# A change to a kernel

A Trainium2 kernel in raw Bass. Each change is traced through the code before it is run; then its result is given, and at the end why.

## The inputs

From the reference program:

~~~python
kernel_name = 'mk_flamingo_gated_d1_seqx_r8_3b58e6'
~~~

The reference program's inputs, by name, type and shape:

~~~text
x: float32 [8, 128, 512]
ctx_4096: float32 [8, 128, 512]
mask_BxSxS2_bk0: bool [8, 128, 128]
g_xattn: float32 [1]
g_ffn: float32 [1]
L0_xattn_position_bias: float32 [32, 128, 128]
L0_xattn_ln_weight: float32 [512]
L0_xattn_w_q: float32 [4096, 512]
L0_xattn_w_k: float32 [4096, 512]
L0_xattn_w_v: float32 [4096, 512]
L0_xattn_w_out: float32 [512, 4096]
L0_ffn_base_W: float32 [512, 512]
L0_ffn_gate_W: float32 [28, 512]
L0_ffn_lora_A: float32 [28, 8, 512]
L0_ffn_lora_B: float32 [28, 512, 8]
~~~

## The kernel

This version passes the check below. Parts that the changes do not touch are left out, as marked.

~~~python
from contextlib import ExitStack
import concourse.bass as bass
from concourse import mybir
F32 = mybir.dt.float32
F32R = mybir.dt.float32r
U8 = mybir.dt.uint8
U32 = mybir.dt.uint32
ALU = mybir.AluOpType
ACT = mybir.ActivationFunctionType
AX = mybir.AxisListType
P = 128
B, S, D = 8, 128, 512
# ... lines 13 to 17 left out
T = B * S
C = D // P
HP = 2
NPH = H // HP
HALF = T // 2
UNITS = HP * 2
BU = B // 2
VC = B // 2
PROJ0 = 2 * UNITS + VC
BANKS = 4
WQ, WK, WV, WO = range(4)
# ... lines 29 to 33 left out
G = B // 2
WARM = 9
LG = 256
NQ = NPH - 1
PRODUCTS = 7
POSTS = 5
COPIES = 3
KPOSTS = 4
AF, SF, TF = 3, 4, 4
FORM = (C // 2) * DH
VG = 4
# ... lines 45 to 50 stand in the diff
        def sb(name, shape, dt=F32):
            return ctx.enter_context(nc.sbuf_tensor(name, shape, dt))
        def sem(name):
            return ctx.enter_context(nc.semaphore(name))
        def bank(name):
            return ctx.enter_context(nc.psum_tensor(name, [P, 512], F32))
        xt_hi, xt_lo = sb("xt_hi", [P, C, T], F32R), sb("xt_lo", [P, C, T], F32R)
        ct_hi, ct_lo = sb("ct_hi", [P, C, T], F32R), sb("ct_lo", [P, C, T], F32R)
# ... lines 59 to 62 left out
        tf_hi, tf_lo = sb("tf_hi", [P, 2, 2, HALF], F32R), sb("tf_lo", [P, 2, 2, HALF], F32R)
# ... lines 64 to 70 left out
        block_sb = sb("block_sb", [P, 2, HP * BU * S])
        k_buf = sb("k_buf", [P, 4, HALF])
# ... lines 73 to 94 left out
        blocks = [block_sb[:, t, :].rearrange("p (a n q) -> p a n q", a=NB, n=HP * BU) for t in range(2)]
        block_spill = [nc.dram_tensor(f"block_spill{t}", (P, NB, HP * BU * Q32), F32, kind="Internal").ap() for t in range(2)]
        xt_raw = attn[:, :].rearrange("p (c t) -> p c t", c=C)
        q_buf = attn[:, 0:HP * T].rearrange("p (j t) -> p j t", j=HP)
        v_sum, w_copy, t_sum = attn[:, 5 * HALF:6 * HALF], attn[:, 6 * HALF:7 * HALF], attn[:, 7 * HALF:8 * HALF]
# ... lines 100 to 104 left out
        t_raw = [comb_flat[:, 0:2 * HALF].rearrange("p (c s) -> p c s", c=2), comb_flat[:, 2 * HALF:].rearrange("p (c s) -> p c s", c=2),
                 xt_raw[:, 2:4, HALF:], xt_raw[:, 2:4, 0:HALF]]
# ... lines 107 to 111 left out
        first_raw = [block_sb[:, n, :].rearrange("p (c s) -> p c s", c=2) for n in range(2)]
        second_raw = [comb_flat[:, n * 2 * HALF:(n + 1) * 2 * HALF].rearrange("p (c s) -> p c s", c=2) for n in range(2)]
        kt_raw = [first_raw[0], second_raw[1], second_raw[0], first_raw[1]]
        def kt_form_at(s, n):
            k, t = ((0, 1), (0, 0), (1, 0), (1, 1))[n]
            return (xt_hi, xt_lo)[s][:, 2 * k:2 * k + 2, half(t)]
        R11, R21, R22, R12 = WK, WV, WQ, WO
        RING = (WK, WQ, WV, WO)
# ... lines 120 to 127 stand in the diff
        v_12 = block_sb[:, :, :].rearrange("p a (m n) -> p (a m) n", m=2)
        def w_block(slot, j, k):
            return w_raw[:, slot, :].rearrange("p (c j d) -> p c j d", c=C, j=HP)[:, 2 * k:2 * k + 2, j, :]
        def q_raw(i):
            return WK if isinstance(i, int) and i == 0 else WQ
        def s_raw(i):
            return WV if isinstance(i, int) and i == 0 else WO
        def wait_q_raw(engine, i):
# ... lines 136 to 146 left out
        xn_ps = [score_ps[0], score_ps[1], turn_ps, pv_ps]
# ... lines 148 to 153 left out
        vx_ps, vy_ps = [score_ps[0], score_ps[1], turn_ps, pv_ps], proj_ps
# ... lines 155 to 160 left out
        def v4_ps(g):
            return vy_ps if g == VG - 1 else vx_ps
        k1_ps, k4_ps, k5_ps, k6_ps, k7_ps = proj_ps[0], proj_ps[2], proj_ps[1], turn_ps, pv_ps
        p1_ps, p2_ps, p5_ps, p6_ps = proj_ps[1], proj_ps[2], proj_ps[0], proj_ps[3]
        def half(t):
            return slice(t * HALF, (t + 1) * HALF)
# ... lines 167 to 174 left out
        xt_raw_done, t_done = sem("xt_raw_done"), sem("t_done")
# ... lines 176 to 179 left out
        vw_in = {r: sem(f"vw_in{r}") for r in (R11, R12, R21, R22)}
        vf_hi, vd_lo, vp_lo, v_sums = sem("vf_hi"), sem("vd_lo"), sem("vp_lo"), sem("v_sums")
# ... lines 182 to 185 left out
        kt_done, kt_hi_done, kt_lo_done = sem("kt_done"), sem("kt_hi_done"), sem("kt_lo_done")
# ... lines 187 to 201 left out
        mask_done, comb_done, tanh_done = sem("mask_done"), sem("comb_done"), sem("tanh_done")
        proj_done, proj_copied = sem("proj_done"), sem("proj_copied")
        scores_done, biased, max_done = sem("scores_done"), sem("biased"), sem("max_done")
        exp_done, scaled, probs_done = sem("exp_done"), sem("scaled"), sem("probs_done")
        turned, turn_copied, blocks_done = sem("turned"), sem("turn_copied"), sem("blocks_done")
        block_out, block_in = ([sem(f"block_{n}{t}") for t in range(2)] for n in ("out", "in"))
        pv_done, at_hi_done, at_split = sem("pv_done"), sem("at_hi_done"), sem("at_split")
        out_done, first_share = sem("out_done"), sem("first_share")
        resid_done, shift_done = sem("resid_done"), sem("shift_done")
        xf_done, xf_turned, xf_hi_done, xf_lo_done = sem("xf_done"), sem("xf_turned"), sem("xf_hi_done"), sem("xf_lo_done")
        logits_done, gap_done, e_gap_done = sem("logits_done"), sem("gap_done"), sem("e_gap_done")
# ... lines 213 to 225 stand in the diff
        @block.sync
        def _(sp):
            def load_w(k, p):
                sp.dma_start(w_raw[:, k, :], weights[p, k] if isinstance(p, int)
                             else weights[bass.ds(p, 1), k].rearrange("a p n -> p (a n)")).then_inc(w_in[k], 16)
            def load_x(i):
                sp.dma_start(acc[:, 2 * i:2 * i + 2, :], x[2 * i:2 * i + 2].rearrange("b s d -> s b d")).then_inc(x_in[i], 16)
            def load_ctx(c, t):
                sp.dma_start(ctx_raw[c][:, half(t)], ctx_t[c][:, half(t)]).then_inc(ctx_in[t][c], 16)
# ... lines 235 to 254 left out
            def load_v_block(g, r):
                sp.dma_start(v_raw(g, r), v_weights[g, (R11, R12, R21, R22).index(r)][:, 0:2 * VN[g]]).then_inc(vw_in[r], 16)
# ... lines 257 to 260 left out
            def load_forms(i):
                sp.wait_ge(qa_lo, i * AF + AF)
                sp.wait_ge(s_step, i * SF + SF)
                load_w(WQ, i + 2)
            def store_q(i, j, t):
                to = q_spill[i + 1] if isinstance(i, int) else q_spill[bass.ds(i + 1, 1)].rearrange("a p j t -> p (a j) t")
                sp.dma_start(to[:, j, half(t)], q_buf[:, j, half(t)]).then_inc(q_stored[j, t], 16)
            def load_block(n, to, k, t):
                sp.dma_start(to, ctx_t[2 * k:2 * k + 2].rearrange("c p t -> p c t")[:, :, half(t)]).then_inc(kc_in[n], 16)
# ... lines 270 to 272 left out
            sp.wait_ge(s_step, SF)
            load_v_block(0, R11)
            sp.wait_ge(qs_lo, SF)
            load_v_block(0, R21)
# ... lines 277 to 288 left out
            sp.wait_ge(t_lo_done, TF)
            load_block(1, second_raw[0], 0, 1)
            load_block(2, second_raw[1], 1, 1)
            sp.wait_ge(proj_copied, PROJ0)
# ... lines 293 to 297 left out
            sp.wait_ge(s_step, NQ * SF)
            load_v_block(0, R22)
            sp.wait_ge(qs_lo, NQ * SF)
            load_v_block(0, R12)
            q_phase(NQ - 1)
            def store_v(g, which, buf, j, t, n):
                h0 = VPAIRS[g][0] * HP * DH + j * VN[g]
                sp.dma_start(v_spill[:, 4 * t + 2 * n:4 * t + 2 * n + 2, h0:h0 + VN[g]],
                             buf[:, 2 * n:2 * n + 2, 0:VN[g]]).then_inc(v_stored[which], 16)
            def after_lo(g, n):
                wait_v_lo(sp, g, n)
            for g in range(VG):
                after_lo(g, 3)
                load_v_block(g + 1, R12) if g < VG - 1 else load_w(WO, 0)
                after_lo(g, 4)
                load_v_block(g + 1, R21) if g < VG - 1 else load_w(WV, NPH)
                for n in range(2):
                    sp.wait_ge(v_copied, g * VCOPIES + 10 + 2 * n)
                    store_v(g, "11", v_11, 0, 0, n)
                    if n == 0:
                        after_lo(g, 5)
                        load_v_block(g + 1, R11) if g < VG - 1 else load_w(WK, 1)
                if g < VG - 1:
                    after_lo(g, 6)
                    load_v_block(g + 1, R22)
# ... lines 323 to 361 left out
            last = VG - 1
# ... lines 363 to 366 left out
            for n in range(2):
                sp.wait_ge(v_last, last * VTILES + 2 * n + 2)
                store_v(last, "22", v_w, 1, 1, n)
            sp.wait_ge(v_post, last * VPOSTS + 14)
            store_v(last, "21a", v_11, 1, 0, 0)
            send_blocks(0, 0)
            sp.wait_ge(v_post, last * VPOSTS + 16)
            store_v(last, "21b", v_11, 1, 0, 1)
# ... lines 375 to 434 left out
        def _(pool):
# ... lines 436 to 442 left out
            def rest(k, p, hi=None, lo=None):
                hi, lo = (w_hi[:, k, :], w_lo[:, k, :]) if hi is None else (hi, lo)
                pool.wait_ge(w_hi_done[k], p + 1)
                pool.tensor_tensor(lo, w_raw[:, k, :], hi.bitcast(F32), ALU.subtract).then_inc(w_lo_done[k], 1)
            def add_mask(p):
                pool.wait_ge(bias_in, (p + 1) * 16)
                for j in range(HP):
                    if isinstance(p, int) and p == 0:
                        pool.wait_ge(kt_lo_done, TF)
                    else:
                        pool.wait_ge(biased, (p - 1) * UNITS + UNITS)
                    pool.tensor_tensor(comb[:, j, :, :], mask_add[:, :, :],
                                       bias_sb[:, j:j + 1, :].to_broadcast([P, B, S]), ALU.add).then_inc(comb_done, 1)
# ... lines 456 to 459 left out
            pool.tensor_tensor(w_lo[:, WV, 0:WN // 2], w_raw[:, WV, 0:WN // 2], w_hi[:, WV, 0:WN // 2].bitcast(F32),
                               ALU.subtract).then_inc(wv_half_lo, 1)
# ... lines 462 to 465 left out
            def s_forms(i):
                s, k = [columns(w_raw, s_raw(i), n) for n in range(SF)], q_raw(i)
# ... lines 468 to 471 left out
                else:
                    pool.wait_ge(qs_hi, i * SF)
                    pool.wait_ge(qs_lo, i * SF)
                pool.tensor_tensor(s[0], w_block(k, 1, 0), w_block(k, 1, 1), ALU.add).then_inc(s_step, 1)
                pool.wait_ge(s_step, i * SF + 1)
                pool.tensor_tensor(s[1], s[0], w_block(k, 0, 0), ALU.subtract).then_inc(s_step, 1)
                pool.tensor_tensor(s[2], w_block(k, 0, 0), w_block(k, 1, 0), ALU.subtract).then_inc(s_step, 1)
                pool.wait_ge(s_step, i * SF + 2)
                pool.tensor_tensor(s[3], w_block(k, 0, 1), s[1], ALU.subtract).then_inc(s_step, 1)
            def rest_s(i, place, n):
                pool.wait_ge(qs_hi, i * SF + (place + 1))
                pool.tensor_tensor(columns(w_lo, WO, n), columns(w_raw, s_raw(i), n), columns(w_hi, WO, n).bitcast(F32),
                                   ALU.subtract).then_inc(qs_lo, 1)
# ... lines 485 to 502 left out
            pool.tensor_tensor(kt_form_at(1, 0), kt_raw[0], kt_form_at(0, 0).bitcast(F32), ALU.subtract).then_inc(kt_lo_done, 1)
            q_phase(NQ - 2)
            def rest_kt(n, place):
                pool.wait_ge(kt_hi_done, place)
                pool.tensor_tensor(kt_form_at(1, n), kt_raw[n], kt_form_at(0, n).bitcast(F32), ALU.subtract).then_inc(kt_lo_done, 1)
            def ks_forms(i):
                s = [columns(w_raw, WQ, n) for n in range(SF)]
# ... lines 510 to 514 left out
                pool.tensor_tensor(s[0], w_block(WK, 1, 0), w_block(WK, 1, 1), ALU.add).then_inc(ks_step, 1)
                pool.wait_ge(ks_step, i * SF + 1)
                pool.tensor_tensor(s[1], s[0], w_block(WK, 0, 0), ALU.subtract).then_inc(ks_step, 1)
                pool.tensor_tensor(s[2], w_block(WK, 0, 0), w_block(WK, 1, 0), ALU.subtract).then_inc(ks_step, 1)
                pool.wait_ge(ks_step, i * SF + 2)
                pool.tensor_tensor(s[3], w_block(WK, 0, 1), s[1], ALU.subtract).then_inc(ks_step, 1)
            def rest_k(i, place, slot, n, raw):
                pool.wait_ge(k_hi, i * PRODUCTS + place)
                pool.tensor_tensor(columns(w_lo, slot, n), raw, columns(w_hi, slot, n).bitcast(F32), ALU.subtract).then_inc(k_lo, 1)
# ... lines 524 to 531 left out
                rest_ka(i, 3, 2, 1, 1)
                rest_ks(i, 4, 1)
                rest_ks(i, 5, 2)
                rest_ka(i, 6, 1, 0, 1)
                rest_ks(i, 7, 3)
            def k_last_sum(i):
                pool.wait_ge(k_copied, i * COPIES + 2)
                pool.wait_ge(k_post, i * KPOSTS + 2)
# ... lines 540 to 546 stand in the diff
                pool.tensor_tensor(v_raw(g, R11), v_raw(g, R11), v_raw(g, R21), ALU.subtract).then_inc(v_sums, 1)
                pool.wait_ge(vw_in[R22], 16 * (g + 1))
                pool.wait_ge(v_sums, g * SF + 1)
                pool.tensor_tensor(v_raw(g, R21), v_raw(g, R21), v_raw(g, R22), ALU.add).then_inc(v_sums, 1)
            def v_second_sums(g):
                pool.wait_ge(v_sums, g * SF + 2)
                wait_v_lo(pool, g, 1)
                pool.tensor_tensor(v_raw(g, R21), v_raw(g, R22), v_raw(g, R11), ALU.subtract).then_inc(v_sums, 1)
                wait_v_lo(pool, g, 2)
                pool.wait_ge(v_sums, g * SF + 3)
                pool.tensor_tensor(v_raw(g, R12), v_raw(g, R12), v_raw(g, R21), ALU.subtract).then_inc(v_sums, 1)
            def v_last_sums(g):
                pool.wait_ge(v_copied, g * VCOPIES + 8)
                for m in range(VTILES):
# ... lines 561 to 578 stand in the diff
            add_mask(1)
            k_last_sum(0)
            k_forms(1)
            rest(WO, 0)
            with pool.Fori(1, LAST - 1) as a:
                pool.wait_ge(probs_done, a * UNITS + UNITS)
                add_mask(a + 1)
                k_last_sum(a)
# ... lines 587 to 589 left out
            add_mask(LAST)
# ... lines 591 to 600 left out
        def _(act):
            def lead(k, p, hi=None):
                act.wait_ge(w_in[k], (p + 1) * 16)
                act.activation(w_hi[:, k, :] if hi is None else hi, w_raw[:, k, :], ACT.Copy).then_inc(w_hi_done[k], 1)
            def copy_proj(p, n, i, dst):
                act.wait_ge(proj_done, n + 1 if isinstance(p, int) and p == 0 else v_before(p) + (n + 1))
                act.activation(dst, proj_ps[i][:, :], ACT.Copy).then_inc(proj_copied, 1)
            def q_at(u):
                return qt[:, u % HP, half(u // HP)]
            def k_at(u):
                return kt[:, u % HP, half(u // HP)]
# ... lines 612 to 615 left out
                for i in range(BU):
                    e = act.activation(probs[:, u, i, :], probs[:, u, i, :], ACT.Exp,
                                       bias=neg_max[:, u, i:i + 1], accum_out=row_sum[:, u, i:i + 1])
                e.then_inc(exp_done, 1)
            def lead_at(a, u, hi=at_hi):
                act.wait_ge(pv_done, a * UNITS + (u + 1))
                act.activation(hi[:, u % HP, half(u // HP)], pv_bank(a, u)[:, :], ACT.Copy).then_inc(at_hi_done, 1)
            def raw_xt(i):
# ... lines 624 to 629 stand in the diff
                               ACT.Copy).then_inc(xt_hi_done, 1)
            act.wait_ge(pow_const, 1)
            act.activation(warm[:, :], pow_half[:, 0, 0:1], ACT.Exp)
            def lead_ctx(c, t):
                act.wait_ge(ctx_in[t][c], 16)
                act.activation(ct_hi[:, c, half(t)], ctx_raw[c][:, half(t)], ACT.Copy).then_inc(ctx_hi_done, 1)
            act.wait_ge(wk_half_in, 16)
            act.activation(w_hi[:, WK, 0:WN // 2], w_raw[:, WK, 0:WN // 2], ACT.Copy).then_inc(wk_half_hi, 1)
# ... lines 638 to 640 left out
            act.activation(w_hi[:, WK, WN // 2:WN], w_raw[:, WK, WN // 2:WN], ACT.Copy).then_inc(w_hi_done[WK], 1)
# ... lines 642 to 648 left out
            act.activation(w_hi[:, WV, 0:WN // 2], w_raw[:, WV, 0:WN // 2], ACT.Copy).then_inc(wv_half_hi, 1)
            act.activation(w_hi[:, WV, WN // 2:WN], w_raw[:, WV, WN // 2:WN], ACT.Copy).then_inc(w_hi_done[WV], 1)
# ... lines 651 to 657 left out
            lead_xt(0)
            lead_xt(1)
            lead_xt(2)
            lead_xt(3)
            copy_proj(0, UNITS + 2, 2, v_dst(2))
            for i in range(G):
                raw_xt(i)
            copy_proj(0, UNITS + 3, 0, q_at(0))
            for i in range(G, B):
# ... lines 667 to 673 stand in the diff
            def lead_s(i, n):
# ... lines 675 to 695 stand in the diff
            def v_lead(g, n):
                done = g * VFORMS + n - 3
                if done > 0:
                    act.wait_ge(v_prod, done * VTILES)
# ... lines 700 to 707 stand in the diff
                act.activation(dst, ps[:, :], ACT.Copy).then_inc(q_copied, 1)
            def q_phase(i):
                first, last = (isinstance(i, int) and i == k for k in (0, NQ - 1))
                product(i, 1)
# ... lines 712 to 717 stand in the diff
                if first:
                    act.wait_ge(t_lo_done, 2)
                else:
                    act.wait_ge(q_post, i * POSTS)
                copy_product(i, w_copy, p5_ps)
# ... lines 723 to 745 stand in the diff
                lead_a(i + 1, 1, 0, 1)
                product(i, 4)
                lead_a(i + 1, 2, 1, 1)
                product(i, 5)
                lead_s(i + 1, 1)
                product(i, 6)
                lead_s(i + 1, 3)
                product(i, 7)
                lead_s(i + 1, 2)
# ... lines 755 to 757 left out
            lead_kt(0, 1)
            q_phase(NQ - 2)
            q_phase(NQ - 1)
            def v_copies(g, first, dst, ps):
                for m in range(VTILES):
                    act.wait_ge(v_prod, g * (VFORMS * VTILES) + {0: 0, 4: 4, 8: 8}[first] + m + 1)
                    act.activation(dst[:, m, 0:VN[g]], ps[m][:, 0:VN[g]], ACT.Copy).then_inc(v_copied, 1)
            def v_group(g):
# ... lines 766 to 768 left out
                v_copies(g, 0, v_t, vx_ps)
                v_lead(g, 3)
# ... lines 771 to 775 left out
                v_lead(g, 4)
# ... lines 777 to 781 left out
                v_copies(g, 8, v_11, vx_ps)
                v_lead(g, 5)
                v_lead(g, 6)
                if g < VG - 1:
                    for n in range(3):
                        v_lead(g + 1, n)
            for g in range(VG):
                v_group(g)
            def k_form(i, slot, n, raw):
                act.activation(columns(w_hi, slot, n), raw, ACT.Copy).then_inc(k_hi, 1)
            def lead_ka(i, n, j, k):
                k_form(i, WK, n, w_block(WK, j, k))
            def lead_ks(i, n):
                act.wait_ge(ks_step, i * SF + (n + 1))
                k_form(i, WQ, n, columns(w_raw, WQ, n))
            def lead_k(i):
# ... lines 798 to 800 left out
                else:
                    act.wait_ge(v_prod, ((VG - 1) * VFORMS + 5) * VTILES)
# ... lines 803 to 809 left out
            def k_copy(i, n, dst, ps):
                act.wait_ge(k_prod, i * PRODUCTS + n)
                act.activation(dst, ps[:, :], ACT.Copy).then_inc(k_copied, 1)
# ... lines 813 to 833 left out
            act.wait_ge(v_prod, VG * VFORMS * VTILES)
# ... lines 835 to 846 left out
            for k, loads in ((WK, NPH + 1), (WQ, NPH)):
                act.wait_ge(w_in[k], 16 * loads)
                act.activation(w_hi[:, k, :], w_raw[:, k, :], ACT.Copy).then_inc(w_hi_done[k], 1)
# ... lines 850 to 870 left out
            def lead_xf(i):
                act.wait_ge(xf_turned, i + 1)
                act.activation(xt_hi[:, :, i * P:(i + 1) * P], score_ps[i % 2][:, :].rearrange("p (c s) -> p c s", c=C),
                               ACT.Copy).then_inc(xf_hi_done, 1)
# ... lines 875 to 877 left out
            def lead_hg(n):
# ... lines 879 to 881 left out
                act.activation(hgt_hi[:, :, :, :], hgt_ps, ACT.Copy).then_inc(hg_hi_done, 1)
# ... lines 883 to 899 left out
        def _(dve):
# ... lines 901 to 905 left out
            def refine(n, at, kinds):
# ... lines 907 to 910 left out
                ordered(dve.scalar_tensor_tensor(out=r, in0=t, scalar=1.5, in1=r, op0=ALU.add, op1=ALU.mult))
            def variances(at):
                for i in range(at.start, at.stop):
                    ordered(dve.bn_aggr(mean_var[:, i, :], stats[:, i, :]))
                return dve.tensor_scalar(root_of[:, 0, at], mean_var[:, at, 1], EPS, None, ALU.add)
            def rest_ctx(c, t):
                dve.wait_ge(ctx_hi_done, t * C + c + 1)
                dve.tensor_tensor(ct_lo[:, c, half(t)], ctx_raw[c][:, half(t)], ct_hi[:, c, half(t)].bitcast(F32),
                                  ALU.subtract).then_inc(ctx_lo_done, 1)
            def rest_w(k, at, hi_done, lo_done, p=0):
                dve.wait_ge(hi_done, p + 1)
                dve.tensor_tensor(w_lo[:, k, at], w_raw[:, k, at], w_hi[:, k, at].bitcast(F32), ALU.subtract).then_inc(lo_done, 1)
# ... lines 923 to 930 left out
            def rest_xt(i, hi_done, lo_done, banks):
                dve.wait_ge(hi_done, i + 1)
                dve.tensor_tensor(xt_lo[:, :, i * P:(i + 1) * P], banks[i % len(banks)][:, :].rearrange("p (c s) -> p c s", c=C),
                                  xt_hi[:, :, i * P:(i + 1) * P].bitcast(F32), ALU.subtract).then_inc(lo_done, 1)
# ... lines 935 to 941 left out
            def x_variances(g):
# ... lines 943 to 946 left out
                dve.tensor_scalar(root_of[:, 1, at], newton[:, 1, at], EPS, None, ALU.add).then_inc(var_done, 1)
            def norm_x(g, tiles):
                def layer(i):
                    dve.tensor_scalar(acc[:, i, :], acc[:, i, :], mean_var[:, i, 0:1], root[:, 0, i:i + 1],
                                      ALU.subtract, ALU.mult).then_inc(acc_done, 1)
# ... lines 952 to 968 left out
            norm_x(0, range(G // 2))
            ordered(x_stats(3))
            x_variances(1)
            norm_x(0, range(G // 2, G))
            for i in range(G):
                rest_xt(i, xt_hi_done, xt_lo_done, xn_ps)
            refine(2, second, 2)
# ... lines 976 to 985 stand in the diff
            def rest_a(i, n, j, k):
# ... lines 987 to 1005 stand in the diff
                if j is not None and not (isinstance(i, int) and i == 0):
                    dve.wait_ge(q_stored[j, t], i * 16)
# ... lines 1008 to 1021 stand in the diff
                dve.tensor_tensor(kt_raw[into], l, r, ALU.subtract).then_inc(kt_done, 1)
            def q_phase(i):
                last = isinstance(i, int) and i == NQ - 1
                if not last:
                    rest_a(i + 1, 0, 0, 0)
                    rest_a(i + 1, 1, 0, 1)
                dve.wait_ge(q_copied, i * COPIES + 1)
                dve.wait_ge(t_lo_done, TF) if isinstance(i, int) and i == 0 else dve.wait_ge(q_post, i * POSTS)
# ... lines 1030 to 1036 stand in the diff
                post(i, 6, q_buf[:, 0, half(1)], p5_ps[:, :], t_sum, 0, 1)
                post(i, 7, v_sum, p6_ps[:, :], s_copy)
                dve.wait_ge(q_post, i * POSTS + 3)
                post(i, 4, q_buf[:, 1, half(0)], p2_ps[:, :], v_sum, 1, 0)
                dve.wait_ge(q_copied, i * COPIES + 2)
                post(i, 2, q_buf[:, 1, half(1)], w_copy, v_sum, 1, 1)
            q_phase(0)
            dve.wait_ge(mask_in, 16)
            dve.tensor_scalar(mask_add[:, :, :], mask_u8[:, :, :], 1.0, -NEG, ALU.subtract, ALU.mult).then_inc(mask_done, 1)
# ... lines 1046 to 1048 left out
            for c in range(4):
                dve.wait_ge(kc_in[c], 16)
            ctx_difference(0, 0, second_raw[0], first_raw[0])
            q_phase(NQ - 5)
            ctx_difference(1, 2, second_raw[1], second_raw[0])
            q_phase(NQ - 4)
            ctx_difference(2, 1, second_raw[1], first_raw[0])
            q_phase(NQ - 3)
# ... lines 1057 to 1062 stand in the diff
                    dve.wait_ge(kt_lo_done, 2)
                dve.tensor_tensor(kt_form_at(1, n), kt_raw[n], kt_form_at(0, n).bitcast(F32), ALU.subtract).then_inc(kt_lo_done, 1)
            def v_add(g, k, m, dst, ps, add, after):
                dve.wait_ge(v_prod, g * (VFORMS * VTILES) + k * VTILES + m + 1)
                if after:
                    dve.wait_ge(v_post, g * VPOSTS + after)
                dve.tensor_tensor(dst[:, m, 0:VN[g]], ps[m][:, 0:VN[g]], add[:, m, 0:VN[g]], ALU.add).then_inc(v_post, 1)
# ... lines 1070 to 1082 stand in the diff
                for m in range(VTILES):
                    v_add(g, 5, m, v_t, vy_ps, v_t, 2 * m + 2)
                dve.wait_ge(v_stored["11"], 32 * g + 32)
                if g < VG - 1:
                    for m in range(VTILES):
                        v_21(g, m)
            for g in range(VG):
                v_group(g)
            def add_bias(a, u):
# ... lines 1092 to 1096 left out
                dve.tensor_tensor(probs[:, u, :, :], score_banks[u][:, :].rearrange("p (b s) -> p b s", b=BU),
                                  comb[:, j, t * BU:(t + 1) * BU, :], ALU.add).then_inc(biased, 1)
# ... lines 1099 to 1118 left out
            def rest_at(a, u, hi=at_hi, lo=at_lo):
                dve.wait_ge(at_hi_done, a * UNITS + (u + 1))
                to = (slice(0, P), u % HP, half(u // HP))
                dve.tensor_tensor(lo[to], pv_bank(a, u)[:, :], hi[to].bitcast(F32), ALU.subtract).then_inc(at_split, 1)
            def add_out(a, b):
                dve.wait_ge(out_done, a * B + (b + 1))
                dve.tensor_tensor(acc[:, b, :], out_banks[b][:, :], acc[:, b, :], ALU.add).then_inc(acc_done, 1)
            def k_posts(i):
                def post(n, dst, ps, add):
                    dve.wait_ge(k_prod, i * PRODUCTS + n)
                    dve.tensor_tensor(dst, ps[:, :], add, ALU.add).then_inc(k_post, 1)
# ... lines 1130 to 1134 left out
                post(3, kt[:, 1, half(0)], k4_ps, k_v)
                post(7, kt[:, 0, half(1)], k5_ps, k_t)
# ... lines 1137 to 1151 left out
            def first_iteration():
                last = VG - 1
                for u in range(UNITS):
                    add_bias(0, u)
                v_21(last, 0)
                normalise(0, 0)
                v_21(last, 1)
                v_21(last, 2)
# ... lines 1160 to 1162 left out
                v_21(last, 3)
# ... lines 1164 to 1182 left out
            def residual(i):
                dve.wait_ge(x2_in[i], 16)
                dve.scalar_tensor_tensor(out=acc[:, i, :], in0=acc[:, i, :], scalar=tanh_g[:, 0:1], in1=x_again[i],
                                         op0=ALU.mult, op1=ALU.add).then_inc(resid_done, 1)
            def last_out(i):
                dve.wait_ge(resid_done, i + 1)
                dve.wait_ge(out_done, (LAST - 1) * B + i + 1)
                dve.scalar_tensor_tensor(out=acc[:, i, :], in0=proj_ps[i % BANKS][:, :], scalar=tanh_g[:, 0:1],
                                         in1=acc[:, i, :], op0=ALU.mult, op1=ALU.add).then_inc(acc_done, 1)
# ... lines 1192 to 1199 left out
            def best(g):
# ... lines 1201 to 1205 left out
                dve.tensor_tensor(gap[:, at], top_v[:, at, 1], top_v[:, at, 0], ALU.subtract).then_inc(gap_done, 1)
# ... lines 1207 to 1210 left out
            def gate(g):
                at = slice(g * G, (g + 1) * G)
                dve.wait_ge(e_gap_done, g + 1)
                ordered(dve.tensor_scalar(gate1[:, at], e_gap[:, at], 1.0, 1.0 / SCALING, ALU.add, ALU.mult))
# ... lines 1215 to 1221 left out
                ordered(dve.tensor_tensor(pick1[:, :, :], pick1[:, :, :], pick2[:, :, :], ALU.add))
# ... lines 1223 to 1228 left out
            def rest_hg(n):
                dve.wait_ge(hg_hi_done, n + 1)
                dve.tensor_tensor(hgt_lo[:, :, :, :], hgt_ps, hgt_hi[:, :, :, :].bitcast(F32),
                                  ALU.subtract).then_inc(hg_lo_done, 1)
            def finish(i):
# ... lines 1234 to 1236 left out
                dve.scalar_tensor_tensor(out=result[:, i % UNITS, :], in0=proj_ps[i % 3][:, :], scalar=tanh_g[:, 1:2],
                                         in1=acc[:, i, :], op0=ALU.mult, op1=ALU.add).then_inc(final_done, 1)
# ... lines 1239 to 1300 left out
        def _(pe):
# ... lines 1302 to 1310 left out
            def q_or_k(u, k, i, each=None):
                act2, j = (xt2, ct2)[k == WK], u % HP
                mm = split_product(proj_ps[i][:, :], lambda s, c: w2[s][:, k, c * HP * DH + j * DH:c * HP * DH + (j + 1) * DH],
                                   lambda s, c: act2[s][:, c, half(u // HP)], C, each)
# ... lines 1315 to 1319 left out
            def v_pair(m, i):
                v_one(2 * m, i)
                v_one(2 * m + 1, i).then_inc(proj_done, 1)
# ... lines 1323 to 1382 left out
            def turn_xn(i):
                pe.wait_ge(xn_done, i + 1)
                if i >= G:
                    pe.wait_ge(xt_lo_done, i - G + 1)
                    pe.wait_ge(xt_raw_done, i - G + 1)
                for c in range(C):
                    mm = pe.transpose(xn_ps[i % G][:, c * P:(c + 1) * P], xn[:, i % G, c * P:(c + 1) * P], ident[:, :])
# ... lines 1390 to 1401 left out
            for t in range(2):
                wait = k_pieces(t)
                for c in range(C):
                    wait(c)
                    for j in range(HP):
                        o = proj_ps[t * HP + j][:, :]
                        at = slice(c * HP * DH + j * DH, c * HP * DH + (j + 1) * DH)
                        for n, (l, r) in enumerate(((0, 0), (1, 0), (0, 1))):
                            mm = pe.matmul(o, w2[l][:, WK, at], ct2[r][:, c, half(t)], start=(c == 0 and n == 0), stop=(c == C - 1 and n == 2))
                        if c == C - 1:
                            mm.then_inc(proj_done, 1)
# ... lines 1413 to 1417 left out
            for m in range(3):
# ... lines 1419 to 1423 left out
                v_one(2 * m + 1, m).then_inc(proj_done, 1)
# ... lines 1425 to 1431 left out
            q_or_k(0, WQ, 0).then_inc(proj_done, 1)
# ... lines 1433 to 1439 left out
            q_or_k(1, WQ, 1, turn_rows).then_inc(proj_done, 1)
            pe.wait_ge(proj_copied, UNITS + 3)
            pe.wait_ge(xt_lo_done, B)
            q_or_k(2, WQ, 2).then_inc(proj_done, 1)
            pe.wait_ge(proj_copied, UNITS + 4)
            q_or_k(3, WQ, 0).then_inc(proj_done, 1)
            v_one(7, 3).then_inc(proj_done, 1)
            a_forms = [[columns(w, WQ, n) for n in range(AF)] for w in (w_hi, w_lo)]
            s_forms = [[columns(w, WO, n) for n in range(SF)] for w in (w_hi, w_lo)]
            A11, A12, A22 = (tuple(f[n] for f in a_forms) for n in range(AF))
            S1, S2, S3, S4 = (tuple(f[n] for f in s_forms) for n in range(SF))
            B11, B21, B22 = (tuple(x[:, 2 * k:2 * k + 2, half(t)] for x in xt2) for k, t in ((0, 0), (1, 0), (1, 1)))
            T1, T2, T3, T4 = (tuple(t_form_at(s, n) for s in range(2)) for n in range(TF))
# ... lines 1453 to 1458 left out
            def q_phase(i):
# ... lines 1460 to 1463 left out
                pe.wait_ge(qs_lo, i * SF + 1)
# ... lines 1465 to 1479 left out
                pe.wait_ge(qs_lo, i * SF + 2)
                if first:
                    pe.wait_ge(t_lo_done, 3)
                    pe.wait_ge(proj_copied, PROJ0)
# ... lines 1484 to 1486 left out
                pe.wait_ge(qs_lo, i * SF + 3)
                pe.wait_ge(q_copied, i * COPIES + 2)
                product(p5_ps, S4, B22, False)
                pe.wait_ge(qs_lo, i * SF + 4)
                if first:
                    pe.wait_ge(t_lo_done, TF)
# ... lines 1493 to 1505 left out
            KS1, KS2, KS3, KS4 = (tuple(columns(w, WQ, n) for w in (w_hi, w_lo)) for n in range(SF))
            KB11, KB21, KB22 = (tuple(x[:, 2 * k:2 * k + 2, half(t)] for x in ct2) for k, t in ((0, 0), (1, 0), (1, 1)))
            KT1, KT2, KT3, KT4 = (tuple(kt_form_at(s, n) for s in range(2)) for n in range(TF))
            VB = {"11": KB11, "21": KB21, "22": KB22}
            def v_product(g, k, x, banks, start, free):
                wait_v_lo(pe, g, k)
                for m in range(VTILES):
                    free(m)
                    for c in range(2):
                        for n, (l, r) in enumerate(((0, 0), (1, 0), (0, 1))):
                            w = v_form(g, r, k)[:, c * VN[g]:(c + 1) * VN[g]]
                            mm = pe.matmul(banks[m][:, 0:VN[g]], x[l][:, c, m * P:(m + 1) * P], w, start=(start and c == 0 and n == 0),
                                           stop=(c == 1 and n == 2), skip_group_check=not start)
                    mm.then_inc(v_prod, 1)
            def copied(g, first):
                return lambda m: pe.wait_ge(v_copied, g * VCOPIES + first + m + 1)
            def posted(g, first, step=1):
                return lambda m: pe.wait_ge(v_post, g * VPOSTS + first + step * m)
# ... lines 1524 to 1530 stand in the diff
                v_product(g, 2, VB["21"], vx_ps, False, copied(g, 0))
                v_product(g, 3, VB["22"], vy_ps, False, copied(g, 4))
                if g == 0:
                    pe.wait_ge(kt_lo_done, 2)
                v_product(g, 4, KT2, vx_ps, True, copied(g, 8))
                if g == 0:
                    pe.wait_ge(kt_lo_done, 3)
                v_product(g, 5, KT3, vy_ps, True, posted(g, 2, 2))
                if g == 0:
                    pe.wait_ge(kt_lo_done, TF)
                if g < VG - 1:
                    v_product(g, 6, KT4, vx_ps, True, posted(g, 1, 2))
# ... lines 1543 to 1546 left out
                v_product(g, 6, KT4, vy_ps, True, posted(g, 9))
# ... lines 1548 to 1707 left out
def kernel(**inputs):
# ... lines 1709 to 1719 left out
    for g, (lo, hi) in enumerate(VPAIRS):
        for n, (j, k) in enumerate(((0, 0), (0, 1), (1, 0), (1, 1))):
            rows = a["L0_xattn_w_v"][lo * HP * DH + j * VN[g]:lo * HP * DH + (j + 1) * VN[g], k * (D // 2):(k + 1) * (D // 2)]
            v_weights[g, n, :, 0:2 * VN[g]] = rows.T.reshape(2, P, VN[g]).transpose(1, 0, 2).reshape(P, 2 * VN[g])
# ... lines 1724 to 1745 left out
~~~

## The check

Each version is built for the chip and then run in the instruction-level simulator with its race detector on. The run must end, and the outputs must be finite and agree with the reference within bounds. A version can fail by a data race, a semaphore race, a deadlock, NaN or inf, wrong values, a read of memory that it has not written, or a refusal by the build. The simulator fills memory that was never written with NaN and refuses most reads of bytes that still belong to an earlier tile.

## Change 1, to the kernel above

~~~diff
--- before.py
+++ after.py
@@ -45,6 +45,7 @@
 VPAIRS = ((1, 5), (5, 9), (9, 13), (13, 16))
 VN = tuple((hi - lo) * DH for lo, hi in VPAIRS)
 VFORMS, VCOPIES, VPOSTS, VTILES = 7, 12, 16, 4
+T_DONE = (G, 2 * G, 3 * G + 1, 2 * G + 1)
 def build(nc, x, ctx_t, weights, v_weights, bias, mask, g_x, g_f, ln_w, out):
     ctx = ExitStack()
     with ctx:
@@ -120,8 +121,13 @@
         V_RAW = (R11, R21, R12, R12, R21, R11, R22)
         def v_raw(g, slot):
             return w_raw[:, slot, 0:2 * VN[g]]
+        def v_form_raw(g, n):
+            return v_first_s1 if g == 0 and n == 1 else v_raw(g, V_RAW[n])
+        def v_sum_at(g, n):
+            return g * SF + ({1: 1, 5: 2, 4: 3, 3: 4} if g == 0 else {5: 1, 1: 2, 4: 3, 3: 4})[n]
         def v_form(g, s, n):
             return (w_hi, w_lo)[s][:, RING[(g * VFORMS + n) % 4], 0:2 * VN[g]]
+        v_first_s1 = block_sb[:, 0, 0:2 * VN[0]]
         v_t = k_buf[:, :, :]
         v_w = attn[:, 4 * HALF:8 * HALF].rearrange("p (m n) -> p m n", m=VTILES)
         v_11 = v_sb[:, :, :].rearrange("p (m b) d -> p m (b d)", m=VTILES)
@@ -213,13 +219,11 @@
         hg_done, hg_turned, hg_hi_done, hg_lo_done = sem("hg_done"), sem("hg_turned"), sem("hg_hi_done"), sem("hg_lo_done")
         ffn_done, final_done = sem("ffn_done"), sem("final_done")
         def v_on_pool(g, n):
-            return n == 1 or (n == 0 and g > 0) or (n == 2 and g == 0)
+            return g > 0 and n < 2
         def v_lo_count(g, n):
             if v_on_pool(g, n):
-                return n if g == 0 else 2 * g + n + 1
-            if g == 0:
-                return 1 if n == 0 else n - 1
-            return 5 * g + n - 1
+                return 2 * (g - 1) + n + 1
+            return 5 * g + n + 1
         def wait_v_lo(engine, g, n):
             engine.wait_ge(vp_lo if v_on_pool(g, n) else vd_lo, v_lo_count(g, n))
         block = ctx.enter_context(nc.Block())
@@ -540,7 +544,7 @@
                 pool.tensor_tensor(kt[:, 1, half(1)], k_w, k_v, ALU.add).then_inc(k_sum, 1)
             def v_rest(g, n):
                 pool.wait_ge(vf_hi, g * VFORMS + n + 1)
-                pool.tensor_tensor(v_form(g, 1, n), v_raw(g, V_RAW[n]), v_form(g, 0, n).bitcast(F32), ALU.subtract).then_inc(vp_lo, 1)
+                pool.tensor_tensor(v_form(g, 1, n), v_form_raw(g, n), v_form(g, 0, n).bitcast(F32), ALU.subtract).then_inc(vp_lo, 1)
             def v_first_sums(g):
                 pool.wait_ge(vw_in[R21], 16 * (g + 1))
                 wait_v_lo(pool, g, 0)
@@ -561,18 +565,16 @@
                     pool.wait_ge(v_post, g * VPOSTS + 9 + m)
                     pool.tensor_tensor(v_w[:, m, 0:VN[g]], v_w[:, m, 0:VN[g]], v_t[:, m, 0:VN[g]], ALU.add).then_inc(v_last, 1)
             rest_kt(1, 2)
-            v_rest(0, 1)
-            v_rest(0, 2)
-            v_second_sums(0)
-            pool.wait_ge(kt_lo_done, TF)
-            pool.wait_ge(mask_done, 1)
-            add_mask(0)
             for g in range(1, VG):
                 v_rest(g, 0)
                 v_first_sums(g)
                 v_rest(g, 1)
                 v_last_sums(g - 1)
                 v_second_sums(g)
+                if g == 1:
+                    pool.wait_ge(kt_lo_done, TF)
+                    pool.wait_ge(mask_done, 1)
+                    add_mask(0)
             k_forms(0)
             v_last_sums(VG - 1)
             pool.wait_ge(probs_done, UNITS)
@@ -624,6 +626,9 @@
                 act.wait_ge(xt_lo_done, i + 1)
                 act.activation(xt_raw[:, :, i * P:(i + 1) * P], xn_ps[i % G][:, :].rearrange("p (c s) -> p c s", c=C),
                                ACT.Copy).then_inc(xt_raw_done, 1)
+            def raw_half(i):
+                act.activation(xt_raw[:, 0:2, i * P:(i + 1) * P], xn_ps[i % G][:, 0:2 * P].rearrange("p (c s) -> p c s", c=2),
+                               ACT.Copy).then_inc(xt_raw_done, 1)
             def lead_xt(i):
                 act.wait_ge(xt_turned, i + 1)
                 act.activation(xt_hi[:, :, i * P:(i + 1) * P], xn_ps[i % G][:, :].rearrange("p (c s) -> p c s", c=C),
@@ -667,7 +672,7 @@
                 lead_xt(i)
             copy_proj(0, UNITS + 4, 1, q_at(1))
             for i in range(G, B):
-                raw_xt(i)
+                raw_half(i)
             def lead_a(i, n, j, k):
                 wait_q_raw(act, i)
                 act.activation(columns(w_hi, WQ, n), w_block(q_raw(i), j, k), ACT.Copy).then_inc(qa_hi, 1)
@@ -675,21 +680,22 @@
                 act.wait_ge(s_step, i * SF + (n + 1))
                 act.activation(columns(w_hi, WO, n), columns(w_raw, s_raw(i), n), ACT.Copy).then_inc(qs_hi, 1)
             def lead_t(n):
-                act.wait_ge(t_done, (1, 2, 4, 3)[n])
+                act.wait_ge(t_done, T_DONE[n])
                 act.activation(t_form_at(0, n), t_raw[n], ACT.Copy).then_inc(t_hi_done, 1)
             lead_s(0, 0)
+            lead_t(0)
             copy_proj(0, UNITS + 5, 2, q_at(2))
-            lead_t(0)
+            lead_t(1)
             lead_s(0, 1)
             lead_s(0, 3)
             act.wait_ge(proj_done, PROJ0 - 1)
             lead_a(0, 0, 0, 0)
-            lead_t(1)
             lead_t(3)
             lead_a(0, 1, 0, 1)
-            lead_s(0, 2)
             copy_proj(0, UNITS + 6, 0, q_at(3))
             lead_a(0, 2, 1, 1)
+            lead_s(0, 2)
+            lead_t(2)
             def lead_kt(n, place):
                 act.wait_ge(kt_done, place)
                 act.activation(kt_form_at(0, n), kt_raw[n], ACT.Copy).then_inc(kt_hi_done, 1)
@@ -700,8 +706,8 @@
                 if n in (0, 2, 6):
                     act.wait_ge(vw_in[V_RAW[n]], 16 * (g + 1))
                 else:
-                    act.wait_ge(v_sums, g * SF + {5: 1, 1: 2, 4: 3, 3: 4}[n])
-                act.activation(v_form(g, 0, n), v_raw(g, V_RAW[n]), ACT.Copy).then_inc(vf_hi, 1)
+                    act.wait_ge(v_sums, v_sum_at(g, n))
+                act.activation(v_form(g, 0, n), v_form_raw(g, n), ACT.Copy).then_inc(vf_hi, 1)
             def product(i, n):
                 act.wait_ge(q_prod, i * PRODUCTS + n)
             def copy_product(i, dst, ps):
@@ -712,6 +718,8 @@
                 if not first:
                     act.wait_ge(q_post, i * POSTS - 2)
                 copy_product(i, s_copy, p1_ps)
+                if last:
+                    lead_kt(1, 3)
                 if not first and not last:
                     lead_a(i + 1, 0, 0, 0)
                 product(i, 2)
@@ -723,23 +731,21 @@
                 if first:
                     copy_proj(0, PROJ0 - 1, 3, v_dst(3))
                     lead_a(1, 0, 0, 0)
-                    lead_t(2)
                 if not last:
                     lead_s(i + 1, 0)
                 product(i, 3)
                 if first:
-                    act.wait_ge(t_done, TF)
+                    act.wait_ge(t_done, G)
                 else:
                     act.wait_ge(q_stored[0, 0], i * 16)
                 copy_product(i, q_buf[:, 0, half(0)], p1_ps)
                 if last:
-                    lead_kt(1, 3)
                     lead_kt(2, 3)
                     product(i, 4)
                     v_lead(0, 0)
-                    v_lead(0, 1)
                     product(i, 6)
                     lead_kt(3, 4)
+                    v_lead(0, 1)
                     product(i, 7)
                     v_lead(0, 2)
                     return
@@ -976,10 +982,12 @@
             norm_x(1, range(G, B))
             for i in range(G, B):
                 rest_xt(i, xt_hi_done, xt_lo_done, xn_ps)
-            def b_block(k, t):
-                return xt_raw[:, 2 * k:2 * k + 2, half(t)]
-            def t_form(n, l, r, op=ALU.subtract):
-                dve.tensor_tensor(t_raw[n], l, r, op).then_inc(t_done, 1)
+            def tile_ps(i, k):
+                return xn_ps[i % G][:, 2 * k * P:(2 * k + 2) * P].rearrange("p (c s) -> p c s", c=2)
+            def tile_of(raw, i):
+                return raw[:, :, (i - G) * P:(i - G + 1) * P]
+            def t_tile(n, i, l, r):
+                dve.tensor_tensor(tile_of(t_raw[n], i), l, r, ALU.subtract).then_inc(t_done, 1)
             def rest_t(n, place):
                 dve.wait_ge(t_hi_done, place)
                 dve.tensor_tensor(t_form_at(1, n), t_raw[n], t_form_at(0, n).bitcast(F32), ALU.subtract).then_inc(t_lo_done, 1)
@@ -987,19 +995,23 @@
                 dve.wait_ge(qa_hi, i * AF + (n + 1))
                 dve.tensor_tensor(columns(w_lo, WQ, n), w_block(q_raw(i), j, k), columns(w_hi, WQ, n).bitcast(F32),
                                   ALU.subtract).then_inc(qa_lo, 1)
-            dve.wait_ge(xt_raw_done, B)
-            t_form(0, b_block(0, 1), b_block(0, 0))
-            dve.wait_ge(t_done, 1)
-            t_form(1, b_block(1, 1), t_raw[0])
-            dve.wait_ge(t_done, 2)
-            t_form(3, b_block(1, 0), t_raw[1])
+            dve.wait_ge(xt_raw_done, G)
+            for i in range(G, B):
+                t_tile(0, i, tile_ps(i, 0), tile_of(xt_raw[:, 0:2, :], i))
+            for i in range(G, B):
+                dve.wait_ge(t_done, i - G + 1)
+                t_tile(1, i, tile_ps(i, 1), tile_of(t_raw[0], i))
+            dve.wait_ge(t_done, 2 * G)
+            dve.tensor_tensor(t_raw[3], xt_raw[:, 2:4, half(0)], t_raw[1], ALU.subtract).then_inc(t_done, 1)
+            rest_t(0, 1)
             rest_a(0, 0, 0, 0)
-            rest_t(0, 1)
+            for i in range(G, B):
+                dve.wait_ge(xt_raw_done, i + 1)
+                t_tile(2, i, tile_ps(i, 1), tile_of(xt_raw[:, 0:2, HALF:], i))
             rest_a(0, 1, 0, 1)
             rest_a(0, 2, 1, 1)
             rest_t(3, 3)
             rest_t(1, 2)
-            t_form(2, b_block(1, 1), b_block(0, 1))
             rest_t(2, 4)
             def post(i, n, dst, ps, add, j=None, t=None):
                 dve.wait_ge(q_prod, i * PRODUCTS + n)
@@ -1008,14 +1020,25 @@
                 dve.tensor_tensor(dst, ps, add, ALU.add).then_inc(q_post, 1)
             def v_rest(g, n):
                 dve.wait_ge(vf_hi, g * VFORMS + n + 1)
-                dve.tensor_tensor(v_form(g, 1, n), v_raw(g, V_RAW[n]), v_form(g, 0, n).bitcast(F32), ALU.subtract).then_inc(vd_lo, 1)
-            def v_first_sums(g):
-                dve.wait_ge(vw_in[R21], 16 * (g + 1))
+                dve.tensor_tensor(v_form(g, 1, n), v_form_raw(g, n), v_form(g, 0, n).bitcast(F32), ALU.subtract).then_inc(vd_lo, 1)
+            def v_first_s1_sum():
+                dve.wait_ge(kt_lo_done, 1)
+                dve.wait_ge(vw_in[R21], 16)
+                dve.wait_ge(vw_in[R22], 16)
+                dve.tensor_tensor(v_first_s1, v_raw(0, R21), v_raw(0, R22), ALU.add).then_inc(v_sums, 1)
+            def v_first_group():
+                v_rest(0, 1)
+                dve.wait_ge(v_sums, 1)
                 dve.wait_ge(vd_lo, 1)
-                dve.tensor_tensor(v_raw(g, R11), v_raw(g, R11), v_raw(g, R21), ALU.subtract).then_inc(v_sums, 1)
-                dve.wait_ge(vw_in[R22], 16 * (g + 1))
-                dve.wait_ge(v_sums, g * SF + 1)
-                dve.tensor_tensor(v_raw(g, R21), v_raw(g, R21), v_raw(g, R22), ALU.add).then_inc(v_sums, 1)
+                dve.tensor_tensor(v_raw(0, R11), v_raw(0, R11), v_raw(0, R21), ALU.subtract).then_inc(v_sums, 1)
+                dve.wait_ge(v_sums, 2)
+                dve.tensor_tensor(v_raw(0, R21), v_raw(0, R22), v_raw(0, R11), ALU.subtract).then_inc(v_sums, 1)
+                v_rest(0, 2)
+                dve.wait_ge(vd_lo, 3)
+                dve.wait_ge(v_sums, 3)
+                dve.tensor_tensor(v_raw(0, R12), v_raw(0, R12), v_raw(0, R21), ALU.subtract).then_inc(v_sums, 1)
+                v_rest(0, 3)
+                v_rest(0, 4)
             def ctx_difference(n, into, l, r):
                 if n:
                     dve.wait_ge(kt_done, n)
@@ -1030,7 +1053,7 @@
                 post(i, 5, t_sum, p6_ps[:, :], s_copy)
                 if last:
                     v_rest(0, 0)
-                    v_first_sums(0)
+                    v_first_s1_sum()
                 if not last:
                     rest_a(i + 1, 2, 1, 1)
                 dve.wait_ge(q_post, i * POSTS + 1)
@@ -1057,6 +1080,7 @@
             ctx_difference(3, 3, first_raw[1], second_raw[1])
             q_phase(NQ - 2)
             q_phase(NQ - 1)
+            v_first_group()
             for n, place in ((2, 3), (3, 4)):
                 dve.wait_ge(kt_hi_done, place)
                 if n == 2:
@@ -1070,13 +1094,14 @@
             def v_21(g, m):
                 v_add(g, 6, m, v_11, v4_ps(g), v_t, 9 + m)
             def v_group(g):
-                for n in range(2 if g else 3, VFORMS):
+                for n in range(2 if g else 5, VFORMS):
                     v_rest(g, n)
                 dve.wait_ge(v_copied, g * VCOPIES + 4)
                 if g:
                     dve.wait_ge(v_stored["12"], 32 * g)
                 else:
                     dve.wait_ge(kt_lo_done, TF)
+                    dve.wait_ge(vd_lo, v_lo_count(0, 1))
                 for m in range(VTILES):
                     v_add(g, 4, m, v_t, vx_ps, v_t, 0)
                     v_add(g, 3, m, v_12, vy_ps, v_t, 2 * m + 1)
@@ -1524,7 +1549,7 @@
             def stage_a_left(m):
                 pe.wait_ge(*((q_post, NQ * POSTS - 3), (q_copied, NQ * COPIES), (q_post, NQ * POSTS - 1), (q_post, NQ * POSTS - 2))[m])
             def v_group(g):
-                v_product(g, 0, VB["11"], vx_ps, True, posted(g - 1, 13) if g else lambda m: pe.wait_ge(xt_raw_done, B))
+                v_product(g, 0, VB["11"], vx_ps, True, posted(g - 1, 13) if g else lambda m: pe.wait_ge(t_done, T_DONE[2]))
                 if g == 0:
                     pe.wait_ge(kt_lo_done, 1)
                 v_product(g, 1, KT1, vy_ps, True, posted(g - 1, 9) if g else stage_a_left)
~~~

### Trace

1. The diff, in order:
   - `T_DONE` = (4, 8, 13, 9) with `G`=4.
   - `v_form_raw`, `v_sum_at` and `v_first_s1` = `block_sb[:, 0, 0:2*VN[0]]` are new.
   - `v_on_pool`/`v_lo_count` move all of group 0 onto `vd_lo`.
   - Pool loses `v_rest(0,1)`, `v_rest(0,2)` and `v_second_sums(0)`, and `add_mask(0)` moves later.
   - ACT gains `raw_half`: half of each bank of `xn_ps`, with no wait inside. `lead_t`, `lead_s(0,2)`, `lead_kt(1,3)` and `v_lead(0,1)` change place.
   - DVE builds T forms 0, 1 and 2 by tiles straight from `xn_ps` (`tile_ps`), and takes group 0's sums (`v_first_s1_sum`, `v_first_group`).
   - PE's first V product waits `t_done` 13 instead of `xt_raw_done` B.

2. T counts. `t_done`: `t_tile(0,4..7)` gives 1..4, `t_tile(1,4..7)` gives 5..8, the `t_raw[3]` subtraction gives 9, and `t_tile(2,4..7)` gives 13. `lead_t(0)` waits 4, `lead_t(1)` 8, `lead_t(3)` 9, `lead_t(2)` 13. The ACT order 0,1,3,2 gives `t_hi_done` 1,2,3,4, matching `rest_t(0,1)`, `rest_t(3,3)`, `rest_t(1,2)`, `rest_t(2,4)`. The counts agree.

3. Could ACT and DVE deadlock here? DVE needs `xt_raw_done` 4, then `qa_hi` 1 after `rest_t(0,1)`. ACT reaches `lead_a(0,0,0,0)` after `lead_t(0)`, `lead_t(1)` and `proj_done` 11, none of which needs a later DVE line. `lead_t(2)` needs 13, and DVE's third tile loop stands before `rest_a(0,1,...)`. No cycle appears.

4. Buffers under `attn`. ACT's first write to `q_buf[:,0,half(0)]` overlies `xt_raw[:,0,half 0]`. Its only remaining reader is `t_tile(0,·)`, finished at `t_done` 4, and `act.wait_ge(t_done, G)` closes it. `w_copy` overlies `t_raw[3]`; its wait `t_lo_done` 2 is met by `rest_t(3,3)`, second on DVE. The destinations of `t_form_at` are in left-out lines, so the earlier `lead_t` places are not judged.

5. V sums of group 0. Sum 1 is R21+R22 into `v_first_s1`, 2 is R11−R21, 3 is R22−R11′ into R21, 4 is R12−R21. `v_sum_at` {1:1, 5:2, 4:3, 3:4} matches. `v_first_s1` takes 1024 columns, exactly `block_sb`'s 2·4·128. Its earlier tenant `kt_raw[0]` is last read by pool's `kt_lo_done` 1, which `v_first_s1_sum` awaits. `v_12` overwrites it after DVE's own `v_rest(0,1)` and `dve.wait_ge(vd_lo, v_lo_count(0, 1))`.

6. `vd_lo` counts. Group 0 gives 1..7 in the order 0,1,2,3,4,5,6. Group 1 n=2 is 8 = 5+3, and group 3 n=6 is 22 = 15+7. `vp_lo`: group 1 gives 1,2 and group 2 gives 3,4. Could pool's `v_sums` increment for group 1 overtake DVE's for group 0? It waits `vw_in[R21]` 32, whose load waits `vd_lo` 5, after sum 4. The order holds.

7. Does `v_rest(0,4)` before the last two kt rests block? `v_lead(0,4)` needs `v_prod` 4 (product 0) and the left-out lines 771 to 775. Product 0 needs `vd_lo` 1 and `t_done` 13; product 1 needs `kt_lo_done` 1 and `vd_lo` 2. The printed lines show no cycle. `add_mask(0)` after `v_second_sums(1)` needs only earlier events.

8. `lead_kt(1,3)` overwrites `xt_hi` block (0,0), which is B11, after product 1. The PE line with the B11 product is left out. `p1_ps` is copied to `s_copy` at product 1, consistent with B11 being spent there. `v_lead(0,1)` moves later, after product 6, which only narrows its hazard on `w_hi[WQ]`.

9. PSUM banks of `xn_ps`. The old `raw_xt` had `act.wait_ge(xt_lo_done, i + 1)`, which put ACT's read of bank i%4 after DVE's `rest_xt(i)` read of it. `raw_xt(i)` consumes nothing that `rest_xt` produces: it reads only the transposed bank and writes `xt_raw`. Its effect is to keep two engines off one bank. `raw_half` has no such wait. Does another line supply the order?
   - ACT runs `lead_xt(4..7)`, then `copy_proj(0, UNITS + 4, ...)`, which waits `proj_done` 9, then `raw_half(4..7)`.
   - K gives `proj_done` 1..4, three V pairs 5..7, Q0 8, Q1 9. Q1 stands before PE's `pe.wait_ge(xt_lo_done, B)`, and its transposes via `turn_xn` wait only `xt_lo_done` up to 4. So `proj_done` 9 does not imply `xt_lo_done` 5..8.
   - DVE's `rest_xt(4)` waits `xt_hi_done` 5 and reads bank 0. ACT's `raw_half(4)` reads bank 0 with nothing ordering the two.

10. The new tile reads meet the same bank. `t_tile(0, 4, tile_ps(4, 0), ...)` follows `dve.wait_ge(xt_raw_done, G)`, that is 4, already met by the first-half `raw_xt(0..3)`. It reads bank 0 over 256 columns and all partitions while `raw_half(4)` may read the same 256 columns. Trip i=5 does so on bank 1, and trip 7 on bank 3. `t_tile(1,i)` waits only DVE's own `t_done`. Only `t_tile(2,i)` waits `xt_raw_done` i+1. Both engines sweep banks 0 to 3 at about the same moment.

11. Does a read against a read count? The Trainium skill's PSUM page says two engines on one bank and quadrant at once collide, ScalarE read with VectorE read included, and that the readers mostly get wrong data. All 128 partitions are read by both, so every quadrant is shared. By contrast `lead_xt(i)` and `rest_xt(i)` are ordered by `xt_hi_done`.

12. PE's reuse of these banks: `v_product(0,0)` waits `t_done` 13, and the third tile loop waited `xt_raw_done` 8, so both readers are finished. That access is closed.

13. Weighing. Counts, sums and buffer reuse hold in the printed lines. What stays open is the pair ACT `raw_half(i)` against DVE `rest_xt(i)`, `t_tile(0,i)` and `t_tile(1,i)` on one PSUM bank, unordered since the `xt_lo_done` wait is gone. The data are unchanged by either read, so the run passes if the detector lets reads overlap. Counted as a bank conflict, it is met first, before any value is compared. The forecast is a data race of the PSUM bank kind, with real doubt about read against read.

Verdict before the run: it fails with a data race (chance of passing: 46 in 100).

### Result

The version failed with a data race.

~~~text
PsumBankConflict: PSUM bank conflict (core 0): Activation READ(score_ps0) and the earlier DVE READ(score_ps0) both use PSUM bank 0, partitions 0-31, and nothing orders them: the earlier instruction is DVE instruction #66 and engine Activation is only synchronized with DVE instructions through #61.
Prior Instruction I-1695 : DVE TensorTensor wait:S[xt_raw_done]>=4 out=[dt.float32@comb_set:[[2048, 128], [512, 2], [1, 128]]] in=[dt.float32@score_ps0_set:[[512, 128], [1, 256]], dt.float32@attn_set:[[4096, 128], [1024, 2], [1, 128]]] op=AluOpType.subtract  update:S[t_done]++1
Current Instruction I-908 : ACT Activation out=[dt.float32@attn_set+512:[[4096, 128], [1024, 2], [1, 128]]] in=[dt.float32@score_ps0_set:[[512, 128], [1, 256]], 0, 1, 0] func=ActivationFunctionType.Copy  update:S[xt_raw_done]++1
~~~

## Trying a fix

Steps 9 to 11 found it. I-1695 is `t_tile(0, 4, ...)`, DVE #66, and I-908 is `raw_half(4)` on bank 0; ACT knows DVE only through #61. A wait on `t_done` i+1 orders `raw_half(i)` after every earlier DVE read; the `t_tile(2, i)` wait closes the rest.

~~~diff
--- before.py
+++ after.py
@@ -628,4 +628,5 @@
                                ACT.Copy).then_inc(xt_raw_done, 1)
             def raw_half(i):
+                act.wait_ge(t_done, i + 1)
                 act.activation(xt_raw[:, 0:2, i * P:(i + 1) * P], xn_ps[i % G][:, 0:2 * P].rearrange("p (c s) -> p c s", c=2),
                                ACT.Copy).then_inc(xt_raw_done, 1)
~~~

`t_tile(1, i)` raises `t_done` to i+1, for i = 4 to 7 the counts 5 to 8, and stands behind `rest_xt(i)` and `t_tile(0, i)` on DVE. Those lines need only `xt_raw_done` 4 and earlier ACT events, so no cycle arises. `t_tile(2, i)` still waits for `raw_half(i)`. The risk left is a second fault hidden behind this one, in the moved `lead_t` and `lead_kt` lines or group 0's sums, where left-out lines decide. Chance of passing: 79 in 100.

The patched version failed with a data race.

~~~text
RaceCondition: Single-core race (core 0)
WRITE(w_hi) without proper synchronization with prior op READ(w_hi) which is PE instruction #223, but this WRITE is only synchronized with PE instructions through #221.
Prior Instruction I-3061 :  PE Matmult out=[dt.float32@proj_ps3_set+256:[[512, 128], [1, 256]]] in=[dt.float32r@w_hi_set+2048:[[4096, 128], [1, 256]], dt.float32r@ct_lo_set+896:[[4096, 128], [1, 128]]] start_tensor_calc=False stop_tensor_calc=False tile_size=(128, 128) tile_position=(0, 0) 
Current Instruction I-942 : ACT Activation wait:S[t_done]>=13 out=[dt.float32r@w_hi_set+2048:[[4096, 128], [1, 1024]]] in=[dt.float32@attn_set+2560:[[4096, 128], [1024, 2], [1, 512]], 0, 1, 0] func=ActivationFunctionType.Copy  update:S[t_hi_done]++1
~~~

### A second try, on top of the first

The bank conflict is gone; another fault that it hid now shows. I-942 reads `attn`+2560, which is `xt_raw[:, 2:4, HALF:]`, after `t_done` 13: it is `lead_t(2)`, writing all 1024 columns of `w_hi` slot WV at +2048. I-3061, PE #223, reads that slot with `ct_lo`+896, token tile 7, into `proj_ps3`+256: it belongs to `v_one(7, 3)`, whose end gives `proj_done` 12, or `PROJ0`. ACT has waited only `proj_done` 11, and knows PE through #221. Before change 1, `lead_t(2)` stood behind `copy_proj(0, PROJ0 - 1, 3, v_dst(3))`, which waits 12; moving it ahead of `q_phase` set this off. The repair can supply `proj_done` 12. A wait directly before `lead_t(2)` does so and keeps its new place. The earlier `lead_t` calls raised no race in this run.

~~~diff
--- before.py
+++ after.py
@@ -697,4 +697,5 @@
             lead_a(0, 2, 1, 1)
             lead_s(0, 2)
+            act.wait_ge(proj_done, PROJ0)
             lead_t(2)
             def lead_kt(n, place):
~~~

`proj_done` 12 comes after the last matmul of `v_one(7, 3)`, so the write to slot WV follows every V product's read, and `rest_t(2, 4)` follows through `t_hi_done` 4. On PE that product precedes `q_phase`, and its printed waits need `proj_copied` 8 and `xt_lo_done` 8, both earlier on ACT and DVE, so no cycle arises. The remaining risk is a third hidden fault in the moved `lead_kt(1, 3)`, `v_lead(0, 1)` or group 0's sums. Chance of passing: 77 in 100.

The patched version passed the check.

The run confirms that `proj_done` 12 closes the second race and that the check finds no third fault; the patched version was not run on a chip. Both waits cure their faults. They give up the freedom of `raw_half(i)` to run before `t_tile(1, i)`, and of `lead_t(2)` to run before the last projection product ends.

The first try's "need only `xt_raw_done` 4 and earlier ACT events" is false: `t_tile(1, i)` also waits DVE's own `t_done` 1 to 4. That `v_one(7, 3)` has no further wait inside rests on left-out lines.

## Why change 1 failed

Two rules decide the case. The first, in the Trainium skill's PSUM page, is that two engines may not use one bank and quadrant at once, reads included. Before the change, `raw_xt(i)` waited `xt_lo_done` i+1, and DVE built the T forms from `xt_raw` in SBUF, so the bank had no second DVE read.

The second is that a write to a buffer must be ordered, directly or through other waits, after the completion of every earlier read of those bytes by another engine. Before the change, the copy of the result of `v_one(7, 3)` supplied this order for `lead_t(2)`.

On a chip. Overlapping reads of one bank and quadrant raise `PSUM_COLLISION` and mostly return wrong data (not run).

The trace in hindsight. Steps 9 to 11 decided the first fault; step 10 names the exact pair. One clause of step 13 is false: it calls `raw_half(i)` against `t_tile(0,i)` and `t_tile(1,i)` "unordered since the `xt_lo_done` wait is gone". That wait would order only `rest_xt(i)`. The tile reads are new, and DVE's wait for `xt_raw_done` 4 is met before `raw_half(4)`. Step 13's "the run passes if the detector lets reads overlap" is false too: the race on `w_hi` would still have failed it.

The first result settles the doubt of step 13: the checker counts read against read. The message does not name the `rest_xt` pair of step 9; in the patched version the wait on `t_done` i+1 orders that pair too.

The trace did not find the second fault. Step 4 left the earlier `lead_t` places unjudged, because the destinations of `t_form_at` are left out; the second message shows the destination of `lead_t(2)`. Step 5's "exactly" 1024 rests on `DH`, whose value is left out. Steps 7 and 8 met left-out lines and said so.

To carry over. When a change lets a second engine read a PSUM bank directly, check that any two accesses by different engines to one bank and quadrant are ordered, reads included. A semaphore count met by earlier tiles does not order the later tile's read. When a write moves earlier, check which waits it leaves behind it, and whether one of them guarded the last reader of its destination.
